# A change to a kernel

A Trainium2 kernel in raw Bass. Each change is traced through the code before it is run; then its result is given, and at the end why.

## The inputs

The reference program's inputs, by name, type and shape:

~~~text
L0_attn_x: float32 [16, 256, 128]
L0_attn_ln_g: float32 [128]
L0_attn_ln_b: float32 [128]
L0_attn_w_qkv: float32 [1024, 128]
L0_attn_w_out: float32 [128, 512]
L0_ffn_router_w: float32 [128, 8]
L0_ffn_router_b: float32 [8]
L0_ffn_sw1: float32 [128, 256]
L0_ffn_sb1: float32 [256]
L0_ffn_sw2: float32 [256, 128]
L0_ffn_sb2: float32 [128]
L0_ffn_rw1: float32 [8, 128, 256]
L0_ffn_rb1: float32 [8, 256]
L0_ffn_rw2: float32 [8, 256, 128]
L0_ffn_rb2: float32 [8, 128]
L1_attn_ln_w: float32 [128]
L1_attn_ln_b: float32 [128]
L1_attn_uv_w: float32 [640, 128]
L1_attn_uv_b: float32 [640]
L1_attn_gamma: float32 [2, 128]
L1_attn_beta: float32 [2, 128]
L1_attn_w: float32 [127]
L1_attn_o_w: float32 [128, 256]
L1_attn_o_b: float32 [128]
L1_ffn_gate_w: float32 [32, 128]
L1_ffn_gate_bias: float32 [32]
L1_ffn_expert_gate: float32 [32, 64, 128]
L1_ffn_expert_up: float32 [32, 64, 128]
L1_ffn_expert_down: float32 [32, 128, 64]
L1_ffn_shared_gate: float32 [128, 128]
L1_ffn_shared_up: float32 [128, 128]
L1_ffn_shared_down: float32 [128, 128]
~~~

## The kernel

This version passes the check below. Parts that the changes do not touch are left out, as marked.

~~~python
from contextlib import ExitStack
import numpy as np
import concourse.bass as bass
from concourse import mybir
F32 = mybir.dt.float32
F32R = mybir.dt.float32r
BF16 = mybir.dt.bfloat16
ALU = mybir.AluOpType
ACT = mybir.ActivationFunctionType
AX_X = mybir.AxisListType.X
P = 128
SEQS, SEQ, D = 16, 256, 128
G = 2
TOK = G * SEQ
TILES = TOK // P
STEPS = SEQS // G
LAST = STEPS - 1
HEADS, DH, WINDOW = 8, 64, 128
PAIRS = HEADS // 2
UNITS = PAIRS * G
E0, HID0 = 8, 256
# ... lines 22 to 41 left out
    def at(self, s, i=None):
        done = s * self.per_step + (self.per_step if i is None else i + 1)
        return self.sem, done * self.unit
# ... lines 45 to 55 left out
    def wait_ge(self, sem, value):
        if value > self.met.get(sem, 0):
            self.met[sem] = value
            self.engine.wait_ge(sem, value)
def two_layers(nc, A, out):
    pe, act, dve, pool, sp = nc.tensor, nc.scalar, nc.vector, nc.gpsimd, nc.sync
    with ExitStack() as ctx:
# ... lines 63 to 75 left out
        wide = sb("wide", [P, PAIRS, TOK])
        wqk_whole, wv_whole = wide[:, 0, :], wide[:, 1, :]
        uvw_whole = wide[:, 2:4, :].rearrange("p a t -> p (a t)")[:, 0:5 * P]
# ... lines 79 to 106 left out
        ident = sb("ident", [P, P])
        short_ident = sb("short_ident", [P, P], BF16)
        mask = sb("mask", [P, 2, P], BF16)
        half_power = sb("half_power", [P, 2, TILES])
        x1 = sb("x1", [P, TILES, D])
        x1s = sb("x1s", [P, TILES, D])
        y1r = sb("y1r", [P, TILES, D])
        y0r = sb("y0r", [P, TILES, D])
        stats = sb("stats", [P, 2, TILES, 6])
        mv = sb("mv", [P, 2, TILES, 2])
        ve = sb("ve", [P, 2, 2, TILES])
        rstd = sb("rstd", [P, 2, 2, TILES])
        shift = sb("shift", [P, 2, 2, TILES])
        yc = [sb("yc0", [P, 2, TOK], F32R), sb("yc1", [P, 2, TOK], F32R)]
        zc = sb("zc", [P, 2, TOK], F32R)
        lg0 = sb("lg0", [P, TILES, E0])
        mx0 = sb("mx0", [P, TILES])
        pr0 = sb("pr0", [P, TILES, E0])
        sm0 = sb("sm0", [P, TILES])
        top0 = sb("top0", [P, TILES, 8])
        mr0 = sb("mr0", [P, TILES, E0])
        wr0 = sb("wr0", [P, E0, TILES])
        wt0 = sb("wt0", [E0, TOK])
        qka = sb("qka", [P, 2, TOK])
        qks = sb("qks", [P, 2, TOK])
        rtmp = sb("rtmp", [P, 2, TOK])
        qr = sb("qr", [P, PAIRS, TOK])
        kr = sb("kr", [P, PAIRS, TOK])
        vr = sb("vr", [P, TILES, HEADS, DH])
        nmax = sb("nmax", [P, 3, 4])
        pw = sb("pw", [P, 2, 4, SEQ])
        pt = sb("pt", [P, 2, 8, P])
        pt2 = sb("pt2", [P, 8, P])
        den = sb("den", [P, 3, 4])
        rden = sb("rden", [P, TILES, HEADS])
        atc = sb("atc", [P, 4, TOK])
        hid = pw[:, :, :, :].rearrange("p r (a b) k -> p (r a) (b k)", b=2)
        z0r = y1r
        lay = pt[:, 1, 4:8, :].rearrange("p a q -> p (a q)")
        wden = pt[0:HEADS, 0, 4:8, :].rearrange("p a q -> p (a q)")
        acc0 = lay
        out0 = [[(y0r if s else x1s)[:, :, :].rearrange("p t d -> p (t d)"),
                 pt[:, 0, 4:8, :].rearrange("p a q -> p (a q)")] for s in range(STEPS)]
        def rows_of(ap):
            return ap.rearrange("p (t d) -> p t d", d=D)
        z1r = orow = rows_of(wide[:, 3, :])
        er1 = sb("er1", [P, TILES * E1])
        sc1 = sb("sc1", [P, TILES, E1])
        ch1 = sb("ch1", [P, TILES, E1])
        top = sb("top", [P, TILES * GROUPS, 8])
        gs1 = sb("gs1", [P, TILES, GROUPS])
        gt1, eq1 = (er1[:, h * 64:(h + 1) * 64].rearrange("p (t e f) -> p t e f", e=GROUPS, f=GROUPS)
                    for h in range(2))
        rk1 = sb("rk1", [P, TILES * GROUPS])
        gm1 = sb("gm1", [P, TILES * GROUPS])
        mk1 = sb("mk1", [P, TILES, E1])
        mr1 = sb("mr1", [P, TILES, E1])
# ... lines 164 to 172 stand in the diff
        vrow = [rtmp[:, g, :].rearrange("p (b e) -> p b e", e=GE) for g in range(G)]
        gu = sb("gu", [P, 2, TOK])
        y1f = [pw[:, 1, 2:4, :].rearrange("p a k -> p (a k)") if s else gu[:, 0, :] for s in range(STEPS)]
        bs = gu[:, 1, :]
        sgl = wide[:, 0:3, :]
        hh = [atc[:, n, :] for n in range(3)] + [
            pt[:, n // 2, 4 * (n % 2):4 * (n % 2) + 4, :].rearrange("p a q -> p (a q)") for n in range(3)]
        ps = ctx.enter_context(nc.psum_tensor("ps", [P, 8, 512], F32))
        scratch0 = nc.dram_tensor("scratch0", (E0, TOK), F32).ap()
        scratch2 = nc.dram_tensor("scratch2", (HEADS, TOK), F32).ap()
        scratch1 = nc.dram_tensor("scratch1", (E1, TOK), F32).ap()
        def bank(k):
            return ps[:, k, :]
        SCORE_RING = (2, 3, 4, 5, 6)
        VALUE_BANK = 1
        TURN_BANKS = (0, 7)
        UPS0 = (4, 5)
        UPS1 = (0, 1, 4, 5)
        ACC = 7
        DOWNS0 = (0, 1)
        def score_bank(u, par):
            return SCORE_RING[(2 * u + par) % 5]
        def pt_of(u):
            return pt2 if u % 3 == 2 else pt[:, u % 3, :, :]
        def affine(s, i):
            return qa1[:, i, :] if s else bank((6, 2)[i])
        def columns0(s):
            return yc[0 if s == 0 else 1]
        def columns1(s):
            return yc[1 if s == LAST else 0]
        LOADED = {n: semaphore("w_" + n) for n in weights}
        X = [event("x_even", 1, 16), event("x_odd", 1, 16)]
        OUT = event("out", 1, 16)
        SCRATCH0, SCRATCH1, SCRATCH2 = (event(n, 1, 16) for n in ("scratch0", "scratch1", "scratch2"))
        DEN_WIDE = event("den_wide", 2, 16)
        WB = [semaphore(f"wb{k}") for k in range(RING)]
        STAGED = [semaphore(f"staged{k}") for k in range(2)]
        CONSTANTS, IDENT, SHORT_IDENT = event("constants"), event("ident"), event("short_ident")
        VARIANCE, RSTD = [event("variance0"), event("variance1")], [event("rstd0"), event("rstd1")]
        SHIFT = [event("shift0"), event("shift1")]
        Y0_ROWS, Z0_ROWS, Y1_ROWS, Z1_ROWS = (event(n) for n in ("y0_rows", "z0_rows", "y1_rows", "z1_rows"))
        Y0_TURNED, Z0_TURNED, Y1_TURNED, Z1_TURNED = (event(n) for n in (
            "y0_turned", "z0_turned", "y1_turned", "z1_turned"))
        Y0_HIGH, Y0_LOW, Y1_COLS, Y1_HIGH, Y1_LOW = (event(n) for n in (
            "y0_high", "y0_low", "y1_cols", "y1_high", "y1_low"))
        Z0_HIGH, Z0_COLS, Z0_LOW, Z1_HIGH, Z1_COLS, Z1_LOW = (event(n) for n in (
            "z0_high", "z0_cols", "z0_low", "z1_high", "z1_cols", "z1_low"))
        WQK_SPLIT, WV_SPLIT, UVW_SPLIT = event("wqk_split"), event("wv_split"), event("uvw_split")
        PROJECTED, SWAPPED, STRAIGHT, TURNED_K, TURNED_Q, ROPED_K, ROPED = (event(n, PAIRS) for n in (
            "projected", "swapped", "straight", "turned_k", "turned_q", "roped_k", "roped"))
        VALUES, VALUE_ROWS = event("values", TILES), event("value_rows", TILES)
        SCORES, MAXIMA, INVERTED, WEIGHED = (event(n, UNITS) for n in (
            "scores", "maxima", "inverted", "weighed"))
        OUT_COLS = event("out_cols", PAIRS)
        EXPS, TRANSPOSED, PT = (event(n, 2 * UNITS) for n in ("exps", "transposed", "pt"))
        DEN_TURNED, DEN_COPIED, NORMALISED = event("den_turned"), event("den_copied"), event("normalised", PAIRS)
        LOGITS0, LOGITS0_ROWS, LOGITS0_LESS, EXP0, WEIGHTS0, WEIGHTS0_TURNED, WT0 = (event(n) for n in (
            "logits0", "logits0_rows", "logits0_less", "exp0", "weights0", "weights0_turned", "wt0"))
        UP0, GELU, DOWN0 = (event(n, 2 * (E0 + 1)) for n in ("up0", "gelu", "down0"))
        WEIGHTED0, ADDED0 = event("weighted0", E0), event("added0", E0 - 2)
        ATTENTION_OUT, JOINED0 = event("attention_out"), event("joined0")
        LAY0, ROWS0, X1, X1S = event("lay0"), event("rows0"), event("x1"), event("x1s")
        LOGITS1, TANH1, WEIGHTS1, WEIGHTS1_TURNED, WT1 = (
            event(n) for n in ("logits1", "tanh1", "weights1", "weights1_turned", "wt1"))
        UV, UV_SILU, AFFINE, SWAPPED1, TURNED1, ROPED1 = (event(n, k) for n, k in (
            ("uv", 3), ("uv_silu", 3), ("affine", 2), ("swapped1", 2), ("turned1", 2), ("roped1", 2)))
        V1, V1_BIASED, V1_SILU, QK1, KERNEL1, KV1, GATED = (event(n, 2) for n in (
            "v1", "v1_biased", "v1_silu", "qk1", "kernel1", "kv1", "gated"))
# ... lines 241 to 248 left out
        def wb_layer1(n, s):
            return WB[n % RING], 16 * min(s + 2, STEPS) + 64 * s + 32 * (n // RING + 1)
# ... lines 251 to 265 left out
        staged = [("sgu", 0)] + [(n, c) for n in ("eg", "eu") for c in range(0, CH1, 4)]
        SPLIT_RW0, SPLIT_W1, SPLIT_STAGED = 0, 1, 4
        def staging(n):
            name, c = staged[n]
# ... lines 270 to 275 left out
        def sp_program():
# ... lines 277 to 328 left out
            def denominators(s):
                w.wait_ge(*DEN_COPIED.at(s))
# ... lines 331 to 341 left out
                for par in range(2):
                    src = bass.AP(tensor=scratch2.tensor, offset=par * TOK,
                                  ap=[[0, 64], [2 * TOK, PAIRS], [1, TOK]])
                    sp.dma_start(wide[64 * par:64 * par + 64, :, :], src).then_inc(*DEN_WIDE.one)
# ... lines 346 to 348 left out
            for s in range(STEPS):
# ... lines 350 to 369 left out
                if s + 2 < STEPS:
# ... lines 371 to 380 left out
        def pe_program():
# ... lines 382 to 426 left out
            def scores(s, u):
                p, g = u // G, u % G
                banks = [score_bank(u, par) for par in range(2)]
# ... lines 430 to 456 left out
            def weigh(s, u):
                p, g, b = u // G, u % G, VALUE_BANK
# ... lines 459 to 468 left out
                m.then_inc(*WEIGHED.one)
# ... lines 470 to 473 left out
            def turn_denominators(s, k):
# ... lines 475 to 479 left out
                freed[k] = DEN_COPIED.at(s)
# ... lines 481 to 500 left out
            def up0(s, e):
                for c in range(2):
                    up0_half(s, e, c)
# ... lines 504 to 523 left out
            def attention_out(s):
                w.wait_ge(LOADED["wo0"], 16)
                w.wait_ge(*NORMALISED.at(s))
                for c in range(4):
                    m = pe.matmul(bank(ACC), wo0[:, c, :], atc[:, c, :], start=False, stop=c == 3)
                m.then_inc(*ATTENTION_OUT.one)
            def rows0(s, k):
                w.wait_ge(*LAY0.at(s))
                take(k)
                for t in range(TILES):
                    m = pe.transpose(bank(k)[:, t * P:(t + 1) * P], lay[:, t * P:(t + 1) * P], ident[:, :])
                m.then_inc(*ROWS0.one)
                freed[k] = X1.at(s)
# ... lines 537 to 568 left out
            def v1(s, h, k):
                take(k)
                for t in range(2):
                    tt = 2 * h + t
                    half, rows = bank(k)[:, t * GE:(t + 1) * GE], slice(tt * P, (tt + 1) * P)
                    pe.matmul(half, zc[:, 0, rows], uvw[:, 0, 3 * P:5 * P], start=True, stop=False)
                    pe.matmul(half, zc[:, 0, rows], uvw[:, 1, 3 * P:5 * P], start=False, stop=False)
                    m = pe.matmul(half, zc[:, 1, rows], uvw[:, 0, 3 * P:5 * P], start=False, stop=True)
                m.then_inc(*V1.one)
                freed[k] = V1_BIASED.at(s, h)
            def qk1(s, g, k):
                w.wait_ge(*ROPED1.at(s, 1))
                take(k)
                for jb in range(2):
                    j0 = g * SEQ + jb * P
                    m = pe.matmul(bank(k)[:, jb * SEQ:(jb + 1) * SEQ], qa1[:, 1, j0:j0 + P],
                                  qa1[:, 0, g * SEQ:(g + 1) * SEQ], start=True, stop=True)
                m.then_inc(*QK1.one)
                freed[k] = KERNEL1.at(s, g)
            def kv1(s, g, k):
                w.wait_ge(*KERNEL1.at(s, g))
                w.wait_ge(*V1_SILU.at(s, 1))
                take(k)
                for ec in range(2):
                    for jb in range(2):
                        m = pe.matmul(bank(k)[:, ec * SEQ:(ec + 1) * SEQ],
                                      vrow[g][:, jb, ec * P:(ec + 1) * P], kk[s][:, g, jb, :],
                                      start=jb == 0, stop=jb == 1)
                m.then_inc(*KV1.one)
                freed[k] = GATED.at(s, g)
            def up1(s, c):
                bg, bu = UPS1[2 * ((c + 1) % 2)], UPS1[2 * ((c + 1) % 2) + 1]
                w.wait_ge(*Y1_LOW.at(s))
                w.wait_ge(*LOW.at(0, SPLIT_STAGED + len(staged) - 1))
                gate, upw = [[sgu[:, part, n, :] if c < 0 else m[:, part, c, :] for part in range(2)]
                             for n, m in enumerate((eg, eu))]
                take(bg)
                long_product(bg, *gate, columns1(s)).then_inc(*GATE.one)
                freed[bg] = SILU.at(s, c + 1)
                take(bu)
                long_product(bu, *upw, columns1(s)).then_inc(*UP.one)
                freed[bu] = HH_WEIGHED.at(s, c + 1)
            def down1(s, c):
                w.wait_ge(LOADED["ed"], 16)
                w.wait_ge(LOADED["sd"], 16)
                w.wait_ge(*hh_event(s, c))
                if c < 0:
                    take(ACC)
                pe.matmul(bank(ACC), sd[:, :] if c < 0 else ed[:, c, :], hh[(c + 1) % len(hh)], start=c < 0,
                          stop=c == CH1 - 1).then_inc(*DOWN.one)
                freed[ACC] = LAY1.at(s)
            def gated_out(s):
                w.wait_ge(LOADED["wo1"], 16)
                w.wait_ge(*GATED.at(s, 1))
                for ec in range(2):
                    m = pe.matmul(bank(ACC), wo1[:, ec, :], gu[:, ec, :], start=False, stop=False)
                m.then_inc(*GATED_OUT.one)
            def attention(s):
                first, second = s == 0, s == 1
                if first:
                    scores(s, 0)
# ... lines 630 to 642 stand in the diff
                    if u == 0 and s > 1:
# ... lines 644 to 651 stand in the diff
                        turn_z1(0, score_bank(4, 1))
                    if u == 5 and second:
                        uv(0, 2, 0, 3)
                    if u == 6 and second:
                        uv(0, 0, 1, 4)
                        v1(0, 0, 5)
                    if u == 6 and not second:
                        up0_half(s, E0, 0)
# ... lines 660 to 667 stand in the diff
                    weigh_pair(s, PAIRS - 1)
                else:
# ... lines 670 to 676 stand in the diff
                x, n, more = s - 1, s + 1, s < LAST
                down0(s, E0)
                up0(s, 1)
                if more:
                    turn_z0(n, 3)
                down0(s, 0)
                up0(s, 2)
                if more:
                    project(n, 0, 2)
                down0(s, 1)
                up0(s, 3)
                if s > 1:
                    turn_weights1(x, 6)
                if more:
                    project(n, 1, 3)
                down0(s, 2)
                up0(s, 4)
                if more:
                    project(n, 2, 6)
                down0(s, 3)
                up0(s, 5)
                if more:
                    project(n, 3, 2)
                down0(s, 4)
                up0(s, 6)
                if more:
                    values(n, 0, 3)
                if s == 0:
                    turn_y0(n, 6)
                down0(s, 5)
                up0(s, 7)
                if more:
                    values(n, 1, 6 if s else 3)
                    values(n, 2, 3 if s else 2)
                if s == 0:
                    logits0(n, 6)
                down0(s, 6)
                if more:
                    values(n, 3, 6 if s else 3)
                attention_out(s)
                if s == 0:
                    scores(n, 0)
                down0(s, 7)
                if s == 0:
                    scores(n, 1)
            def experts0_and_chain1(s):
                x, n = s - 1, s + 1
                down0(s, E0)
                up0(s, 1)
                down0(s, 0)
                turn_y1(x, 3)
                up0(s, 2)
                qk1(x, 0, 6)
                qk1(x, 1, 2)
                down0(s, 1)
                logits1(x, 3)
                up0(s, 3)
# ... lines 734 to 737 left out
                up0(s, 4)
                down0(s, 3)
                project(n, 0, 6)
                up0(s, 5)
# ... lines 742 to 744 left out
                up0(s, 6)
                down0(s, 5)
                values(n, 1, 3)
                up0(s, 7)
# ... lines 749 to 756 left out
            def experts1(s):
# ... lines 758 to 760 left out
                rows0(s, 6)
# ... lines 762 to 784 left out
                v1(s, 0, 6)
# ... lines 786 to 788 left out
                v1(s, 1, 3)
# ... lines 790 to 825 left out
            for s in range(STEPS):
# ... lines 827 to 844 left out
        def act_program():
# ... lines 846 to 859 left out
            def y1_cols(s, k):
                w.wait_ge(*Y1_TURNED.at(s))
                if s == 0:
                    w.wait_ge(*LOW.at(0, SPLIT_STAGED + len(staged) - 1))
# ... lines 864 to 875 left out
            def value_rows(s, t, k):
                w.wait_ge(*VALUES.at(s, t))
                w.wait_ge(*WEIGHED.at(s - 1))
                copy(vr[:, t, :, 0:DH], bank(k).rearrange("p (h d) -> p h d", d=DH), VALUE_ROWS)
            def exps(s, u, par):
# ... lines 881 to 886 left out
                for qt in range(2):
                    j = 2 * par + qt
                    m = act.activation(
                        pw[:, u % 2, j, :], ps[:, score_bank(u, par), qt * SEQ:(qt + 1) * SEQ], ACT.Exp,
                        bias=nmax[:, u % 3, j:j + 1], scale=1.0, accum_out=den[:, u % 3, j:j + 1])
                m.then_inc(*EXPS.one)
            def out_cols(s, p):
                w.wait_ge(*WEIGHED.at(s, G * p + G - 1))
                if p == PAIRS - 1 and s > 1:
                    w.wait_ge(*GATED.at(s - 1))
                copy(atc[:, p, :], bank(VALUE_BANK), OUT_COLS)
            def denominators(s, k):
                w.wait_ge(*DEN_TURNED.at(s))
                copy(wden, bank(k)[0:HEADS, :], DEN_COPIED)
            def exp0(s):
                w.wait_ge(*LOGITS0_LESS.at(s))
                act.activation(pr0[:, :, :], lg0[:, :, :], ACT.Exp).then_inc(*EXP0.one)
            def wt0_copy(s, k):
                w.wait_ge(*WEIGHTS0_TURNED.at(s))
                copy(wt0[:, :], bank(k)[0:E0, :], WT0)
            def gelu(s, e):
                for c in range(2):
                    gelu_half(s, e, c)
            def gelu_half(s, e, c):
                n = 2 * place0(e) + c
                w.wait_ge(*UP0.at(s, n))
                if n < 4:
                    w.wait_ge(*TRANSPOSED.at(s, 2 * 6 + n))
                else:
                    w.wait_ge(*DOWN0.at(s, n - 4))
                act.activation(hid[:, n % 4, :], bank(UPS0[n % 2]), ACT.Gelu,
                               bias=cols[:, C_B1 + 2 * e + c:C_B1 + 2 * e + c + 1],
                               scale=1.0).then_inc(*GELU.one)
            def lay1(s):
                w.wait_ge(*DOWN.at(s))
                act.activation(lay[:, :], bank(ACC), ACT.Identity, bias=cols[:, C_OB:C_OB + 1],
                               scale=1.0).then_inc(*LAY1.one)
            def normalise(layer, twice, s, dst, src, done):
                w.wait_ge(*SHIFT[layer].at(s))
                for t in range(TILES):
                    m = act.activation(dst[:, t, :], src[:, t, :], ACT.Identity,
                                       bias=shift[:, layer, twice, t:t + 1],
                                       scale=rstd[:, layer, twice, t:t + 1])
                m.then_inc(*done.one)
            def y0_rows(s):
                if s > 1:
                    w.wait_ge(*ADDED0.at(s - 1))
                normalise(0, 0, s, y0r, xin[:, s % 2, :, :], Y0_ROWS)
            def z0_rows(s):
                w.wait_ge(*X1S.at(s - 2))
                normalise(0, 1, s, z0r, xin[:, s % 2, :, :], Z0_ROWS)
            def y1_rows(s):
                normalise(1, 0, s, y1r, x1, Y1_ROWS)
            def z1_rows(s):
                w.wait_ge(*NORMALISED.at(s))
                normalise(1, 1, s, z1r, x1, Z1_ROWS)
            def tanh1(s, k):
                w.wait_ge(*LOGITS1.at(s))
                act.activation(er1[:, :], bank(k)[:, 0:TILES * E1], ACT.Tanh, scale=0.5).then_inc(*TANH1.one)
            def wt1_copy(s, k):
                w.wait_ge(*WEIGHTS1_TURNED.at(s))
                w.wait_ge(*SCRATCH1.at(s - 1))
                copy(wt1[:, :], bank(k)[0:E1, :], WT1)
            def uv_silu(s, c, i, dst, k):
                w.wait_ge(*UV.at(s, i))
# ... lines 952 to 958 stand in the diff
                w.wait_ge(*UV_SILU.at(s, 0))
# ... lines 960 to 965 stand in the diff
            def v1_silu(s, h):
                w.wait_ge(*V1_BIASED.at(s, h))
                act.activation(vrow[h][:, :, :], vrow[h][:, :, :], ACT.Silu).then_inc(*V1_SILU.one)
            def silu(s, c):
                w.wait_ge(*GATE.at(s, c + 1))
                if c >= 2:
                    w.wait_ge(*hh_event(s, c - 3))
                else:
                    if s < LAST:
                        w.wait_ge(*NORMALISED.at(s + 1))
                    if s:
                        w.wait_ge(*hh_event(s - 1, (14, 15, 13)[c + 1]))
# ... lines 978 to 983 stand in the diff
                for u in range(1, UNITS):
# ... lines 985 to 992 stand in the diff
                        wt0_copy(s, score_bank(5, 1))
                    if u == 5 and second:
                        z1_cols(0, score_bank(4, 1))
                    exps(s, u, 1)
                    if u in (3, 5) and s > 1:
                        out_cols(s, u // G - 1)
                    if u == 3 and second:
                        z1_rows(0)
                if second:
# ... lines 1002 to 1012 stand in the diff
                    if s > 1:
                        out_cols(s, 2)
                    gelu_half(s, E0, 1)
                    gelu_half(s, 0, 0)
                    out_cols(s, 3)
                    denominators(s, 6)
                gelu_half(s, 0, 1)
                if second:
                    affine1(0)
            def experts0(s):
                x, n, more = s - 1, s + 1, s < LAST
                if more:
                    z0_rows(n)
                gelu(s, 1)
                if more:
                    z0_cols(n, 3)
                gelu(s, 2)
                gelu(s, 3)
                if s > 1:
                    wt1_copy(x, 6)
                gelu(s, 4)
                gelu(s, 5)
                if s == 0:
                    y0_rows(n)
                gelu(s, 6)
                if more:
                    value_rows(n, 0, 3)
                if s == 0:
                    y0_high(n, 6)
                gelu(s, 7)
                if more:
                    value_rows(n, 1, 6 if s else 3)
                    value_rows(n, 2, 3 if s else 2)
                if more:
                    value_rows(n, 3, 6 if s else 3)
            def experts0_and_chain1(s):
                x, n = s - 1, s + 1
                y1_rows(x)
                gelu(s, 1)
                y1_cols(x, 3)
                z0_rows(n)
                gelu(s, 2)
                y1_high(x)
                tanh1(x, 3)
                gelu(s, 3)
                z0_cols(n, 6)
                gelu(s, 4)
                gelu(s, 5)
                gelu(s, 6)
                value_rows(n, 0, 3)
                gelu(s, 7)
                value_rows(n, 1, 3)
                value_rows(n, 2, 3)
                value_rows(n, 3, 3)
                wt1_copy(x, 3)
            def experts1(s):
                x, n, more = s - 1, s + 1, s < LAST
# ... lines 1070 to 1083 left out
                uv_silu(s, 2, 0, bs[:, :], 3)
# ... lines 1085 to 1087 left out
                uv_silu(s, 0, 1, ut[s][0], 2)
                uv_silu(s, 1, 2, ut[s][1], 3)
# ... lines 1090 to 1092 left out
                v1_silu(s, 0)
                silu(x, 9)
                v1_silu(s, 1)
# ... lines 1096 to 1102 left out
                if more:
                    y1_high(s)
                    exp0(n)
# ... lines 1106 to 1116 left out
            for s in range(STEPS):
# ... lines 1118 to 1127 left out
        def dve_program():
# ... lines 1129 to 1148 left out
            def shifts(layer, s):
                w.wait_ge(*RSTD[layer].at(s))
                mean = mv[:, layer, :, 0]
                dve.scalar_tensor_tensor(
                    out=shift[:, layer, :, :], in0=spread(mean, [(0, 2), (2, TILES)]), scalar=-1.0,
                    in1=rstd[:, layer, :, :], op0=ALU.mult, op1=ALU.mult).then_inc(*SHIFT[layer].one)
# ... lines 1155 to 1192 left out
            def maxima(s, u):
                first, second = score_bank(u, 0), score_bank(u, 1)
                w.wait_ge(*SCORES.at(s, u))
                w.wait_ge(*(EXPS.at(s, 2 * (u - 3) + 1) if u >= 3 else EXPS.at(s - 1)))
                parts = [(first, 0, 2)] if second == first + 1 else [(first, 0, 1), (second, 1, 1)]
# ... lines 1198 to 1202 left out
            def pt_copy(s, u, par):
                w.wait_ge(*TRANSPOSED.at(s, 2 * u + par))
                if u >= 3:
                    w.wait_ge(*WEIGHED.at(s, u - 3))
# ... lines 1207 to 1246 left out
            def route0_weights(s):
                w.wait_ge(*EXP0.at(s))
                w.wait_ge(*SCRATCH0.at(s - 1))
                own(dve.tensor_reduce(sm0[:, :], pr0[:, :, :], AX_X, ALU.add))
                own(dve.reciprocal(mx0[:, :], sm0[:, :]))
                own(dve.tensor_tensor(pr0[:, :, :], pr0[:, :, :], spread(mx0[:, :], [(1, TILES), (0, E0)]),
                                      ALU.mult))
                dve.scalar_tensor_tensor(
                    out=wr0[:, :, :].rearrange("p e t -> p t e"), in0=mr0[:, :, :], scalar=TAKEN, in1=pr0[:, :, :],
                    op0=ALU.is_equal, op1=ALU.mult).then_inc(*WEIGHTS0.one)
            def weigh0(s, e):
# ... lines 1258 to 1260 left out
                if e == 0:
                    w.wait_ge(*WEIGHED.at(s))
# ... lines 1263 to 1281 left out
            def x1_rows(s, k):
                w.wait_ge(*ROWS0.at(s))
                w.wait_ge(*X1S.at(s - 1))
                dve.tensor_tensor(x1[:, :, :], xin[:, s % 2, :, :], bank(k).rearrange("p (t d) -> p t d", d=D),
                                  ALU.add).then_inc(*X1.one)
# ... lines 1287 to 1339 left out
                                  spread(vb[:, :], [(0, 2), (1, GE)]), ALU.add).then_inc(*V1_BIASED.one)
            def rope1_add(s, i):
                w.wait_ge(LOADED["rope1"], 16)
                own(dve.tensor_tensor(seqs(affine(s, i)), seqs(affine(s, i)), table(rope1, 0), ALU.mult))
                w.wait_ge(*TURNED1.at(s, i))
                dve.tensor_tensor(qa1[:, i, :], affine(s, i), qs1[:, i, :], ALU.add).then_inc(*ROPED1.one)
            r = relb[:, :, :]
            flipped = bass.AP(tensor=r.tensor, offset=r.offset + SEQ - 1,
                              ap=[list(r.ap[0]), [SEQ, 2], [-1, SEQ]])
            def kernel1(s, g, k):
                w.wait_ge(LOADED["relb"], 16)
                w.wait_ge(*QK1.at(s, g))
                own(dve.scalar_tensor_tensor(
                    out=kk[s][:, g, :, :], in0=bank(k).rearrange("p (j i) -> p j i", i=SEQ),
                    scalar=float(D) ** -0.5, in1=flipped, op0=ALU.mult, op1=ALU.add))
                dve.scalar_tensor_tensor(
                    out=kk[s][:, g, :, :], in0=kk[s][:, g, :, :], scalar=0.0, in1=kk[s][:, g, :, :],
                    op0=ALU.max, op1=ALU.mult).then_inc(*KERNEL1.one)
            def gate1(s, g, k):
                w.wait_ge(*KV1.at(s, g))
                w.wait_ge(*UV_SILU.at(s, 2))
                if s == 0:
                    w.wait_ge(*LOGITS1.at(0))
                    w.wait_ge(*Y1_LOW.at(0))
                for ec in range(2):
                    m = dve.tensor_tensor(
                        gu[:, ec, g * SEQ:(g + 1) * SEQ], bank(k)[:, ec * SEQ:(ec + 1) * SEQ],
                        ut[s][ec][:, g * SEQ:(g + 1) * SEQ], ALU.mult)
                m.then_inc(*GATED.one)
            def weighted(s, c):
                h, k = (c + 1) % len(hh), UPS1[2 * ((c + 1) % 2) + 1]
                w.wait_ge(*UP.at(s, c + 1))
                if c < 0:
                    w.wait_ge(*DOWN.at(s - 1))
                    w.wait_ge(*SILU.at(s, 0))
                    dve.tensor_tensor(hh[h], bank(k), sgl[:, 0, :], ALU.mult).then_inc(*HH_WEIGHED.one)
                    return
                if c >= 5:
                    w.wait_ge(*DOWN.at(s, c - 5))
                w.wait_ge(*wb_layer1(c // 2, s))
                dve.tensor_tensor(hh[h], bank(k), wb[:, c % (2 * RING), :], ALU.mult).then_inc(*HH_WEIGHED.one)
                if c >= CH1 - 2:
                    w.wait_ge(*SILU.at(s, c + 1))
                    w.wait_ge(*HH_WEIGHED.at(s, c + 1))
                    dve.tensor_tensor(hh[h], hh[h], sgl[:, (c + 1) % 3, :], ALU.mult).then_inc(*HH_DVE.one)
            def split_high(high, whole):
                dve.tensor_copy(high, whole).then_inc(*HIGH.one)
            def attention(s):
                first, second = s == 0, s == 1
                if first:
                    maxima(s, 0)
                    maxima(s, 1)
                    route0_logits(0, 6)
                    rope_out(s, 1, 3)
                    rope_in(s, 3, 1)
                for u in range(UNITS):
                    pt_copy(s, u, 0)
# ... lines 1397 to 1414 stand in the diff
                        route0_less(s)
                    if u == 4 and first:
                        route0_weights(s)
                    if u == 5 and first:
                        variance0(1)
                    if u == 4 and second:
                        z1_low(0, score_bank(4, 1))
                    if u == 6 and second:
                        v1_bias(0, 0, 5)
                if second:
                    v1_bias(0, 1, 2)
                    variance0(2)
                if first:
                    shifts(0, 1)
            def experts0(s):
                x, n, first, more = s - 1, s + 1, s == 0, s < LAST
                if s > 1:
                    route1_mask(x)
                    route1_top(x)
                    route1_weights(x)
                if more:
                    z0_low(n, 3)
                weigh0(s, 0)
                if more:
                    rope_in(n, 0, 2)
                weigh0(s, 1)
                if more:
                    rope_in(n, 1, 3)
                    rope_out(n, 0, 2)
                weigh0(s, 2)
                if more:
                    rope_in(n, 2, 6)
                    rope_out(n, 1, 3)
                weigh0(s, 3)
                if more:
                    rope_in(n, 3, 2)
                    rope_out(n, 2, 6)
                weigh0(s, 4)
                if more:
                    rope_out(n, 3, 2)
                if first:
                    y0_low(n, 6)
                weigh0(s, 5)
                weigh0(s, 6)
                if first:
                    route0_logits(n, 6)
                    route0_top(n)
                    route0_less(n)
                join0(s)
                if first:
                    maxima(n, 0)
                weigh0(s, 7)
                lay0(s)
                if first:
                    maxima(n, 1)
            def experts0_and_chain1(s):
                x, n = s - 1, s + 1
                swap1(x, 0)
                swap1(x, 1)
                shifts(0, n)
# ... lines 1475 to 1505 left out
            def experts1(s):
                x, n, more = s - 1, s + 1, s < LAST
                weighted(x, -1)
                x1_rows(s, 6)
# ... lines 1510 to 1515 left out
                shifts(1, s)
# ... lines 1517 to 1521 left out
                if s + 2 < STEPS:
# ... lines 1523 to 1525 left out
                if s + 2 < STEPS:
                    shifts(0, s + 2)
# ... lines 1528 to 1560 left out
                if more:
                    route0_weights(n)
# ... lines 1563 to 1565 left out
            shifts(0, 0)
# ... lines 1567 to 1575 left out
            for s in range(STEPS):
# ... lines 1577 to 1587 left out
        def pool_program():
# ... lines 1589 to 1616 left out
            def normalise(s, p):
                w.wait_ge(*DEN_WIDE.at(s))
                w.wait_ge(*OUT_COLS.at(s))
                pool.tensor_tensor(atc[:, p, :], atc[:, p, :], wide[:, p, :], ALU.mult).then_inc(*NORMALISED.one)
# ... lines 1621 to 1628 left out
                w.wait_ge(*SILU.at(s, c + 1))
                pool.tensor_tensor(hh[h], hh[h], sgl[:, (c + 1) % 3, :], ALU.mult).then_inc(*HH_POOL.one)
            def rope1_turn(s, i):
                w.wait_ge(LOADED["rope1"], 16)
                w.wait_ge(*SWAPPED1.at(s, i))
                pool.tensor_tensor(seqs(qs1[:, i, :]), seqs(qs1[:, i, :]), table(rope1, 1),
                                   ALU.mult).then_inc(*TURNED1.one)
            def shortcut(s):
                w.wait_ge(*Y1_ROWS.at(s))
                w.wait_ge(*OUT_ROWS.at(s - 1))
                pool.tensor_tensor(x1s[:, :, :], x1[:, :, :], y1r[:, :, :], ALU.add).then_inc(*X1S.one)
            def rope_add_k(s, p):
                w.wait_ge(*STRAIGHT.at(s, p))
                w.wait_ge(*ROPED_K.at(s, p - 1))
                w.wait_ge(*TURNED_K.at(s, p))
                pool.tensor_tensor(kr[:, p, :], kr[:, p, :], rtmp[:, p % 2, :], ALU.add).then_inc(*ROPED_K.one)
            def rope_add_q(s, p):
                w.wait_ge(*ROPED.at(s, p - 1))
                w.wait_ge(*TURNED_Q.at(s, p))
                pool.tensor_tensor(qr[:, p, :], qr[:, p, :], qka[:, p % 2, :], ALU.add).then_inc(*ROPED.one)
            def split_low(low, whole, high):
                pool.tensor_tensor(low, whole, high.bitcast(F32), ALU.subtract).then_inc(*LOW.one)
            def split(high, low, whole):
                own(pool.tensor_copy(high, whole))
                split_low(low, whole, high)
            def split_wv():
                w.wait_ge(LOADED["wv"], 16)
                own(pool.tensor_copy(wv[:, 0, :], wv_whole))
                pool.tensor_tensor(wv[:, 1, :], wv_whole, wv[:, 0, :].bitcast(F32),
                                   ALU.subtract).then_inc(*WV_SPLIT.one)
            def split_uvw():
                w.wait_ge(LOADED["uvw"], 16)
                own(pool.tensor_copy(uvw[:, 0, :], uvw_whole))
                pool.tensor_tensor(uvw[:, 1, :], uvw_whole, uvw[:, 0, :].bitcast(F32),
                                   ALU.subtract).then_inc(*UVW_SPLIT.one)
            def split_w1(i):
                w.wait_ge(LOADED["w1"], 16)
                rows = slice(3 * i, 3 * i + 3)
                split(w1[:, 0, rows, :], w1[:, 1, rows, :], w1_whole[:, rows, :])
            def split_staged(n):
                w.wait_ge(STAGED[n % 2], 16 * (n // 2 + 1))
                half, _, parts = staging(n)
                split(*parts, half)
            def attention(s):
                if s == 0:
                    rope_turn(0, 2)
                    rope_add_k(0, 2)
                    rope_add_q(0, 2)
                    rope_turn(0, 3)
                    rope_add_k(0, 3)
                    rope_add_q(0, 3)
                    for i in range(3):
                        split_w1(i)
                    split_uvw()
                    for n in range(3):
                        split_staged(n)
                    power(0, 1)
# ... lines 1686 to 1693 stand in the diff
                n, more = s + 1, s < LAST
                if s == 0:
                    rope_turn(n, 0)
                    add0(s, 1)
                    rope_turn(n, 1)
                    normalise(s, 0)
                    add0(s, 2)
                    rope_turn(n, 2)
                    normalise(s, 1)
                    add0(s, 3)
                    rope_turn(n, 3)
                    normalise(s, 2)
                    add0(s, 4)
                    normalise(s, 3)
                    add0(s, 5)
                    add0(s, 6)
                    return
                if more:
                    rope_turn(n, 0)
                normalise(s, 0)
                if more:
                    rope_turn(n, 1)
                add0(s, 1)
                normalise(s, 1)
                if more:
                    rope_turn(n, 2)
                add0(s, 2)
                normalise(s, 2)
                if more:
                    rope_turn(n, 3)
                add0(s, 3)
                normalise(s, 3)
                add0(s, 4)
                add0(s, 5)
                add0(s, 6)
            def experts0_and_chain1(s):
                x, n = s - 1, s + 1
                rope1_turn(x, 0)
                rope1_turn(x, 1)
                normalise(s, 0)
                shortcut(x)
                normalise(s, 1)
                add0(s, 1)
                add0(s, 2)
                normalise(s, 2)
                add0(s, 3)
                normalise(s, 3)
                rope_turn(n, 0)
                add0(s, 4)
                rope_add_k(n, 0)
                rope_turn(n, 1)
                rope_add_k(n, 1)
                add0(s, 5)
                rope_turn(n, 2)
                rope_add_k(n, 2)
                add0(s, 6)
                rope_turn(n, 3)
                rope_add_k(n, 3)
            def experts1(s):
# ... lines 1753 to 1757 left out
                if s + 2 < STEPS:
# ... lines 1759 to 1774 left out
            for s in range(STEPS):
# ... lines 1776 to 1816 left out
def lay_out(i):
    def t(a):
        return np.asarray(a)
    rows = lambda a: t(a).reshape(STEPS, TILES, P, D).transpose(0, 2, 1, 3)
# ... lines 1821 to 1859 left out
def kernel(**inputs):
# ... lines 1861 to 1866 left out
    out = nc.dram_tensor("out", (STEPS, P, TILES, D), F32, kind="ExternalOutput").ap()
# ... lines 1868 to 1870 left out
    return got.reshape(STEPS, P, TILES, D).transpose(0, 2, 1, 3).reshape(SEQS, SEQ, D)
~~~

## The check

Each version is built for the chip and then run in the instruction-level simulator with its race detector on. The run must end, and the outputs must be finite and agree with the reference within bounds. A version can fail by a data race, a semaphore race, a deadlock, NaN or inf, wrong values, a read of memory that it has not written, or a refusal by the build. The simulator fills memory that was never written with NaN and refuses most reads of bytes that still belong to an earlier tile.

## Change 1, to the kernel above

~~~diff
--- before.py
+++ after.py
@@ -164,9 +164,9 @@
         sm1 = sb("sm1", [P, TILES])
         wr1 = sb("wr1", [P, TILES, E1])
         wt1 = sb("wt1", [E1, TOK])
-        def half_pt(r):
-            return pt[:, r, 0:4, :].rearrange("p a q -> p (a q)")
-        ut = [[wide[:, 3, :], atc[:, 3, :]] if s else [half_pt(0), half_pt(1)] for s in range(STEPS)]
+        def half_pt2(r):
+            return pt2[:, 4 * r:4 * r + 4, :].rearrange("p a q -> p (a q)")
+        ut = [[wide[:, 3, :], atc[:, 3, :]] if s else [half_pt2(0), half_pt2(1)] for s in range(STEPS)]
         kk = [(pw[:, 0, :, :] if s else qks[:, :, :].rearrange("p a (b k) -> p (a b) k", k=SEQ)).rearrange(
             "p (g j) k -> p g j k", g=G) for s in range(STEPS)]
         qa1, qs1 = qka, qks
@@ -630,13 +630,15 @@
                     logits0(0, 6)
                     scores(s, 1)
                 for u in range(UNITS):
-                    if u and second:
+                    if u > 1 and second:
                         weigh(s, u - 1)
                     if s > 1 and u > 1 and u % G == 1:
                         weigh_pair(s, u // G - 1)
                     turn(s, u, 0)
-                    if u and first:
+                    if u and first or u == 1 and second:
                         weigh(s, u - 1)
+                    if u == 0 and second:
+                        rows0(0, VALUE_BANK)
                     if u < 3 and s > 1:
                         scores(s, u + 2)
                     turn(s, u, 1)
@@ -644,8 +646,6 @@
                         rows1(s - 2, 1)
                     if u < UNITS - 2 and (u > 2 or s < 2):
                         scores(s, u + 2)
-                    if u == 0 and second:
-                        rows0(0, score_bank(0, 1))
                     if u == 5 and first:
                         turn_weights0(s, score_bank(5, 1))
                     if u == 4 and second:
@@ -660,8 +660,9 @@
                     if u == 7 and not second:
                         up0_half(s, E0, 1)
                 if second:
+                    v1(0, 1, 2)
                     uv(0, 1, 2, 0)
-                    v1(0, 1, 2)
+                    up0(s, E0)
                 else:
                     up0_half(s, 0, 0)
                 if s > 1:
@@ -670,7 +671,6 @@
                     weigh(s, 7)
                 turn_denominators(s, 6)
                 if second:
-                    up0(s, E0)
                     up0_half(s, 0, 0)
                 up0_half(s, 0, 1)
             def experts0(s):
@@ -952,7 +952,7 @@
                 if s == 0 and c == 2:
                     w.wait_ge(*LOW.at(0, SPLIT_STAGED + len(staged) - 1))
                 elif s == 0:
-                    w.wait_ge(*WEIGHED.at(1, 6 + c))
+                    w.wait_ge(*WEIGHED.at(1, 5))
                 act.activation(dst, bank(k), ACT.Silu, bias=cols[:, C_UVB + c:C_UVB + c + 1],
                                scale=1.0).then_inc(*UV_SILU.one)
             def affine1(s):
@@ -960,6 +960,7 @@
                 w.wait_ge(*QK1.at(s - 1))
                 if s == 0:
                     w.wait_ge(*V1_BIASED.at(0))
+                    w.wait_ge(*DEN_COPIED.at(1))
                 for i in range(2):
                     act.activation(affine(s, i), bs[:, :], ACT.Identity, bias=cols[:, C_BETA + i:C_BETA + i + 1],
                                    scale=cols[:, C_GAMMA + i:C_GAMMA + i + 1]).then_inc(*AFFINE.one)
@@ -978,6 +979,8 @@
                 act.activation(sgl[:, (c + 1) % 3, :], bank(UPS1[2 * ((c + 1) % 2)]), ACT.Silu).then_inc(*SILU.one)
             def attention(s):
                 first, second = s == 0, s == 1
+                if second:
+                    exp0(s)
                 if first or second:
                     exps(s, 0, 0)
                     exps(s, 0, 1)
@@ -985,8 +988,6 @@
                     exps(s, u, 0)
                     if u in (3, 5, 7) and s < 2:
                         out_cols(s, u // G - 1)
-                    if u == 1 and second:
-                        exp0(s)
                     if u == 4 and first:
                         exp0(s)
                     if u == 6 and first:
@@ -1002,11 +1003,11 @@
                     uv_silu(0, 2, 0, bs[:, :], 3)
                     uv_silu(0, 0, 1, ut[0][0], 4)
                     v1_silu(0, 0)
+                    v1_silu(0, 1)
+                    uv_silu(0, 1, 2, ut[0][1], 0)
+                    gelu(s, E0)
                     out_cols(s, 3)
                     denominators(s, 6)
-                    uv_silu(0, 1, 2, ut[0][1], 0)
-                    v1_silu(0, 1)
-                    gelu(s, E0)
                     gelu_half(s, 0, 0)
                 else:
                     gelu_half(s, E0, 0)
@@ -1397,18 +1398,18 @@
                     if u == 0 and s > 1:
                         maxima(s, 2)
                     pt_copy(s, u, 1)
+                    if u == 0 and second:
+                        x1_rows(0, VALUE_BANK)
                     if u == 1 and s > 1:
                         out_rows(s - 2, 1)
                     if u and u < UNITS - 2 or u == 0 and s < 2:
                         maxima(s, u + 2)
                     invert(s, u)
-                    if u == 0 and second:
-                        x1_rows(0, score_bank(0, 1))
+                    if u == 1 and second:
                         variance1(0)
                     if u == 2 and second:
+                        route0_weights(s)
                         shifts(1, 0)
-                    if u == 1 and second:
-                        route0_weights(s)
                     if u == 1 and first:
                         route0_top(s)
                     if u == 2 and first:
@@ -1686,8 +1687,10 @@
                     for n in range(3, 5):
                         split_staged(n)
                 if s == 1:
+                    for n in range(5, 7):
+                        split_staged(n)
                     power(1, 0)
-                    for n in range(5, len(staged)):
+                    for n in range(7, len(staged)):
                         split_staged(n)
                     power(0, 2)
             def experts0(s):
~~~

### Trace

1. Hunks in order.
 - `ut[0]` moves from `pt[:, 0/1, 0:4, :]` to `pt2[:, 0:4, :]` and `pt2[:, 4:8, :]`.
 - PE attention at s=1: `weigh(1,0)` moves behind `turn(1,1,0)`. `rows0(0, ...)` moves from bank 3 at the end of trip 0 to bank 1, between `turn(1,0,0)` and `turn(1,0,1)`.
 - PE tail: `v1(0,1,2)` comes before `uv(0,1,2,0)`, and `up0(s,E0)` before `weigh(s,7)`.
 - ACT `uv_silu` for c=0,1 waits `WEIGHED.at(1,5)` instead of 6 and 7.
 - `affine1(0)` gains a wait on `DEN_COPIED.at(1)`.
 - ACT `exp0(1)` moves ahead of the loop. In the tail `v1_silu(0,1)`, `uv_silu(0,1,2)` and `gelu(s,E0)` precede `out_cols(s,3)` and `denominators`.
 - DVE: `x1_rows(0)` moves to bank 1, before `maxima(1,2)`; `variance1(0)` goes to u=1; `route0_weights(1)` to u=2.
 - Pool: staged splits 5 and 6 precede `power(1,0)`.

2. `ut` shape: `pt2` is [P, 8, P], so each half is 4 x 128 = 512 columns, equal to TOK. `ut[0][0]` is blocks 0..3 and `ut[0][1]` blocks 4..7, with no overlap. The dtype is F32 by the default that `pt` also shows in the same `sb` form. No new allocation is made.

3. Are the bytes of `pt2` free when `uv_silu(0,0,1)` writes them? `pt_of(u)` gives `pt2` for u%3 == 2, so at s=1 for u=2 and 5. The last reader is `weigh(1,5)`, which increments `WEIGHED`. `w.wait_ge(*WEIGHED.at(1, 5))` is exactly that. u=6 and 7 use `pt[:,0]` and `pt[:,1]`, so the weaker wait suffices for both halves.

4. Who overwrites `pt2` before `gate1(0, g)` reads it? The next `pt2` write is `pt_copy(2,2)`, on DVE, and `gate1` is on DVE in the chain for x=0, which belongs to step 1. The Trainium skill's ScalarE, VectorE and GpSimdE queues are strict FIFO, so the DVE read precedes the later DVE write; long stretches with semaphore waits lie between. `gate1` itself waits `UV_SILU.at(s, 2)`, all three. `hh`, `lay`, `wden` and `out0` name `pt`, never `pt2`.

5. Bank 1 for `rows0(0)`: previous users are `down0` of step 0 through DOWNS0=(0,1), read by DVE `weigh0`. `rows0` waits `LAY0.at(0)`, and `lay0(0)` follows `weigh0(0,7)` on DVE, so those reads are done. `take(k)` adds the recorded wait.

6. Can `weigh(1,0)` overwrite bank 1 before `x1_rows(0, VALUE_BANK)` reads it? `rows0` records `freed[k] = X1.at(s)` with k=1. The PT value that `weigh(1,0)` needs comes from `pt_copy(1,0,1)`, which precedes `x1_rows` on DVE, so PT alone does not cover it. The lines of `weigh` that would call `take` are left out. The printed code already has the same shape: for s>1, `rows1(s - 2, 1)` at u=0 fills bank 1 for `out_rows(s - 2, 1)`, and `weigh_pair` then uses VALUE_BANK at u=3. Likewise `down0` shares bank 1 with `weigh`. That reuse is consistent with a `freed` record on bank 1; it is not proof, so this remains the main risk.

7. Does the new order there deadlock? PE: `turn(1,0,0)`, `rows0`, `turn(1,0,1)`, `scores(1,2)`, `turn(1,1,0)`, `weigh(1,0)`. DVE: `pt_copy(0,0)`, `pt_copy(0,1)`, `x1_rows`, `maxima(1,2)`, `invert`. `x1_rows` waits only `ROWS0` and the trivial `X1S.at(-1)`, and both PE steps precede it. `exps(1,0)` and `exps(1,1)` need maxima 0 and 1, made in `experts0(0)`. No cycle.

8. `lay` is `pt[:,1,4:8]`, overwritten by `pt_copy(1,1,1)`. DVE has waited `ROWS0` in `x1_rows` before reaching u=1, so `rows0` has read it. Bank 3, formerly shared with `rows0`, now goes straight from `scores(1,0)` to `scores(1,3)` ((2·3)%5 = 1).

9. `exp0(1)` at the front of ACT waits `LOGITS0_LESS.at(1)`, from `route0_less(n)` in DVE's `experts0(0)`. That precedes `maxima(1,0)`, so ACT loses nothing it needs to unblock DVE. Writing `pr0` follows step 0's readers, which are earlier on DVE. `route0_weights(1)` still waits `EXP0` and `SCRATCH0.at(0)`.

10. Pool and DVE: `shifts(1,0)` at u=2 waits `RSTD[1]`, from `power(1,0)`, fed by `variance1(0)` at u=1. Pool now needs `STAGED` for 5 and 6 first. Could SP withhold those until DVE passes u=2? The staging lines of SP are left out. ACT's `uv_silu(0,2,...)` already waited for every staged `LOW` inside attention(1), so the loads cannot hang on anything after it. No printed work of the trips u=2..7 is shown feeding SP; `wt0_copy` inside `attention` is for `first` only. LOW increments keep their order n=5,6,7 and on.

11. PE tail banks. `v1(0,1,2)`: bank 2 was last `scores(1,7)` par 1 (15%5=0), read by `exps(1,7,1)`; `take` waits it. `uv(0,1,2,0)` uses bank 0, released by the u=7 copy. `up0(1,E0)` uses banks 4 and 5, last held by `uv(0,0,1,4)` and `v1(0,0,5)`; both readers run before ACT's `gelu` and in DVE u=6. UV order 0,1,2 and V1 order 0,1 are unchanged, so counts still match.

12. ACT tail cycle check: `v1_silu(0,1)` needs DVE `v1_bias(0,1,2)`, behind u=7's `pt_copy` and `invert`, which need only finished exps, PE transposes and `weigh(1,4)`. `uv_silu(0,1,2)` and `gelu(1,E0)` need PE work ahead of `weigh(1,7)`. `out_cols(1,3)` then needs `WEIGHED` 7, whose predecessor in bank 1, pair 2, was copied at ACT u=7. PE reaches `weigh(1,7)` without waiting for `out_cols(3)`. Closed.

13. `hid` lives in `pw`. `gelu_half` n=0,1 waits `TRANSPOSED` 12 and 13, so u=6's weights have been transposed before being overwritten; n=2,3 waits 14 and 15. `weigh(1,7)` reads `pt`, not `pw`. The earlier gelu is safe.

14. `wden` is `pt[0:8,0,4:8]`, read by `weigh(1,6)`. `denominators` still follows `out_cols(1,3)` with its `WEIGHED` 7 wait. `affine1(0)` writes banks 6 and 2: bank 6 is held by the denominators, closed by the new `DEN_COPIED.at(1)`; bank 2 by `V1_BIASED.at(0)`.

15. Weighing: no printed line yields a fault. The riskiest new access is `rows0` and `x1_rows` in bank 1 against `weigh(1,0)`; `freed[k] = X1.at(s)` closes it provided `weigh` takes its bank, as the `rows1(s - 2, 1)` pattern suggests. Next is the pool wait before `power(1,0)`. A pass is forecast.

Verdict before the run: it passes the check (chance of passing: 80 in 100).

### Result

The version passed the check.

## Why change 1 passed

A near version failed with a data race:

~~~text
RaceCondition: Single-core race (core 0)
WRITE(ps) without proper synchronization with prior op READ(ps) which is Activation instruction #148, but this WRITE is only synchronized with Activation instructions through #146.
Prior Instruction I-784 : ACT Activation wait:S[s_den_turned]>=2 out=[dt.float32@pt_set+512:[[2048, 8], [1, 512]]] in=[dt.float32@ps_set+3072:[[4096, 8], [1, 512]], 0, 1, 0] func=ActivationFunctionType.Copy  update:S[s_den_copied]++1
[cut]
~~~

From that version to this one:

~~~diff
--- before.py
+++ after.py
@@ -961,4 +961,5 @@
                 if s == 0:
                     w.wait_ge(*V1_BIASED.at(0))
+                    w.wait_ge(*DEN_COPIED.at(1))
                 for i in range(2):
                     act.activation(affine(s, i), bs[:, :], ACT.Identity, bias=cols[:, C_BETA + i:C_BETA + i + 1],
@@ -1407,8 +1408,7 @@
                     if u == 1 and second:
                         variance1(0)
-                    if u == 3 and second:
-                        shifts(1, 0)
                     if u == 2 and second:
                         route0_weights(s)
+                        shifts(1, 0)
                     if u == 1 and first:
                         route0_top(s)
~~~

The weak spot is PSUM bank 6 on the scalar engine. `denominators(s, 6)` copies it into `wden`, and `affine1(0)` later writes it, since `affine(0, 0)` is `bank((6, 2)[0])`.

The change moves `gelu(s, E0)` ahead of `denominators(s, 6)`. In the kernel before, it came after. There, the later `gelu_half` calls waited for `UP0` products whose banks 4 and 5 had first to be released by those gelus. That likely ordered the denominator copy as well; the release lines of `up0_half` are left out. In the new order the same chain ends at the second `E0` gelu, before `out_cols` and the copy.

The message fits this count: the read is #148, and synchronization reaches only #146, with `out_cols(s, 3)` between them. Its input offset 3072 is 6 x 512, its output `pt_set+512` over 8 partitions is `wden`, and its wait `s_den_turned>=2` belongs to step 1. The cut message does not name the writer; it is likely the first activation of `affine1(0)`.

`w.wait_ge(*DEN_COPIED.at(1))` restores the order directly. If that is the writer, the message and the repair give the rule: the checker wants a semaphore path or an explicit drain even between two conflicting instructions of this engine. The Trainium skill describes the scalar queue as strict FIFO, and the pass settles nothing about the chip.

The trace in hindsight. The forecast was right. Step 14 decided it: "closed by the new `DEN_COPIED.at(1)`" names the one differing line that concerns this read; the other difference moves `shifts(1, 0)` from trip 3 to trip 2 and writes no PSUM. It did not say why moving the gelus made that wait necessary, and step 15 put the main risk on bank 1 instead.

Step 4 leans on queue order for `pt2`; by the rule above, queue order alone would not satisfy the checker, so the semaphore waits that it only mentions have to carry that order. Step 6 rested on the left-out lines of `weigh` and `weigh_pair`; the simulator pass shows that bank 1 is ordered there, without showing which line does it. Step 10 rested on the left-out staging lines of SP; the pass settles that no deadlock arises. Step 11's release of bank 0 by the u=7 copy and step 13's places for n=0 to 3 rest on unprinted code too.

To carry over. When work is moved ahead of a read on the same engine, check whether a later overwrite was ordered after that read only through the moved work's semaphores; if so, the overwrite needs a wait that covers the read, such as one on the read's own completion event, or an explicit drain.
